# A change to a kernel

A Trainium2 kernel in raw Bass. Each change is traced through the code before it is run; then its result is given, and at the end why.

## The inputs

From the reference program:

~~~python
kernel_name = 'mk_seq_postln_d1_jaxref_r4_cf3726'
_drawn_inputs = setup_inputs
def setup_inputs(seed: int=0):
    np.random.seed(seed)
    _w = jnp.asarray
    def _L0_attn_setup():
        import jax, jax.numpy as jnp
        import numpy as np
        import math
        D_MODEL = 256
        N_HEADS = 16
        D_HEAD = D_MODEL // N_HEADS
        key = jax.random.key(seed)
        k1, k2, k3 = jax.random.split(key, 3)
        x = jax.random.normal(k1, (4, 512, D_MODEL), dtype=jnp.float32)
        s = 1.0 / math.sqrt(D_MODEL)
        W_qkv = jax.random.uniform(k2, (3 * D_MODEL, D_MODEL), jnp.float32, -s, s)
        W_proj = jax.random.uniform(k3, (D_MODEL, D_MODEL), jnp.float32, -s, s)
        return {'x': x, 'W_qkv': W_qkv, 'W_proj': W_proj}
    _L0_attn_in = _L0_attn_setup()
    def _L0_ffn_setup():
        import jax, jax.numpy as jnp
        import numpy as np
        DIM = 256
        HIDDEN = 768
        SCALE = 1.0 / 127.0
        def _dequant(w_int, dtype):
            return w_int.astype(dtype) * jnp.asarray(SCALE, dtype)
        key = jax.random.key(seed)
        k_x, k_g, k_u, k_d = jax.random.split(key, 4)
        x = jax.random.normal(k_x, (4, 512, DIM), dtype=jnp.float32)
        w_gate = jax.random.randint(k_g, (HIDDEN, DIM), -127, 128, dtype=jnp.int32)
        w_up = jax.random.randint(k_u, (HIDDEN, DIM), -127, 128, dtype=jnp.int32)
        w_down = jax.random.randint(k_d, (DIM, HIDDEN), -127, 128, dtype=jnp.int32)
        return {'x': x, 'w_gate': w_gate, 'w_up': w_up, 'w_down': w_down}
    _L0_ffn_in = _L0_ffn_setup()
    _d = {'L0_attn_x': _L0_attn_in['x'], 'L0_attn_W_qkv': _L0_attn_in['W_qkv'], 'L0_attn_W_proj': _L0_attn_in['W_proj'], 'L0_ffn_w_gate': _L0_ffn_in['w_gate'], 'L0_ffn_w_up': _L0_ffn_in['w_up'], 'L0_ffn_w_down': _L0_ffn_in['w_down']}
    _x0 = _d['L0_attn_x']
    _d['L0_attn_x'] = jax.random.normal(jax.random.fold_in(jax.random.key(seed), 1), (8, 1024, 256), dtype=_x0.dtype)
    del _x0
    return _d
def setup_inputs(seed=0):
    import zlib
    import numpy as np
    out = dict(_drawn_inputs(seed))
    spreads = {}
    factors = {}
    for name, (base, spread) in spreads.items():
        noise = np.random.default_rng([zlib.crc32(name.encode()), seed]).standard_normal(out[name].shape)
        drawn = base * np.exp(spread * noise) if base else spread * noise
        out[name] = jnp.asarray(drawn.astype(out[name].dtype))
    for name, factor in factors.items():
        out[name] = (out[name] * factor).astype(out[name].dtype)
    return out
~~~

## The kernel

This version passes the check below. Parts that the changes do not touch are left out, as marked.

~~~python
from contextlib import ExitStack
import concourse.bass as bass
from concourse import mybir
F32 = mybir.dt.float32
BF16 = mybir.dt.bfloat16
F16 = mybir.dt.float16
I32 = mybir.dt.int32
ALU = mybir.AluOpType
ACT = mybir.ActivationFunctionType
# ... lines 10 to 17 stand in the diff
    ns, nu, hg = len(slots), len(unit_items), 4
    whole = hg * sum(w for _, _, w in slots)
    pe = act = dve = pool = o_free = 0
    st_free, s_free = [0, 0, 0], [0, 0]
    pv_ready, pairs_used, parts_ready, rows_ready = {s: 0 for s in range(ahead)}, 0, 0, 0
    for turn in range(4):
# ... lines 24 to 26 left out
        while n < end or p < ns or turns or m < units_to:
# ... lines 28 to 40 left out
            start, _, what = min(ready, key=lambda c: c[1])
            pe = max(pe, start)
            if what == "st":
# ... lines 44 to 50 stand in the diff
                n, st_cols = n + 1, st_cols + w
# ... lines 52 to 57 left out
            elif what == "mT":
                order.append(("mT",))
                pe += COLS
                act = max(act, pe + PE_ACT) + COPY_ROWS
                st_free[n % 3] = act + ACT_PE
# ... lines 63 to 72 stand in the diff
                    dve += SPLIT
                    parts_ready = dve + DVE_PE
            elif what == "pv":
# ... lines 76 to 79 left out
                if p == ns or slots[p][0] != slots[p - 1][0]:
                    half = slots[p - 1][0]
# ... lines 82 to 95 left out
def block_kernel(nc, x, w_qkv, w_proj, w_gate, w_up, w_down, out):
    P = 128
    B, T, D = x.shape
    HID = w_gate.shape[0]
    H = 16
    DH = D // H
    NTOK = B * T
    CH = 512
    NCH = NTOK // CH
    TILES = CH // P
    KC = D // P
    HC = HID // P
    QT = T // P
    HG = 4
    NG = H // HG
    GROUPS = B * NG
    EPS = 1e-5
# ... lines 113 to 121 stand in the diff
    diagonal = [s for s, (half, kt, w) in enumerate(slots) if kt >= half * HQ]
    NS = len(slots)
    NE = NS * HG
    NM = HG * QT
# ... lines 126 to 134 stand in the diff
    HALF_END = [HQ - 1, NS - 1]
    AHEAD = 2
    xf = x.rearrange("b t d -> (b t) d")
# ... lines 138 to 144 stand in the diff
    a_tiles = a_dram.rearrange("(c p) d -> p c d", p=P)
    with ExitStack() as ctx:
        def sb(name, shape, dt):
            return ctx.enter_context(nc.sbuf_tensor(name, shape, dt))
        def sem(name):
            return ctx.enter_context(nc.semaphore(name))
        ps = ctx.enter_context(nc.psum_tensor("ps", [P, 8, 512], F32))
# ... lines 152 to 168 stand in the diff
        wup_b = sb("wup_b", [P, HC, D], BF16)
        wdown_b = sb("wdown_b", [P, KC, HID], BF16)
        x1 = [sb(f"x1_{i}", [P, TILES, D], F32) for i in range(2)]
# ... lines 172 to 175 left out
        with ExitStack() as early:
            def sb_early(name, shape, dt):
                return early.enter_context(nc.sbuf_tensor(name, shape, dt))
            wqkv_n = sb_early("wqkv_n", [P, 3 * KC, D], F32)
            wgate_n = sb_early("wgate_n", [P, HC, D], I32)
            wup_n = sb_early("wup_n", [P, HC, D], I32)
            wdown_n = sb_early("wdown_n", [P, KC, HID], I32)
# ... lines 183 to 197 stand in the diff
        a_sb = v_sb
        a_t = x_t[0]
# ... lines 200 to 208 left out
        w_loaded = {n: sem(f"w_loaded_{n}") for n in ("qkv", "proj", "gate", "up", "down")}
        consts_ready = sem("consts_ready")
        preset = sem("preset")
# ... lines 212 to 215 left out
        late_wt_copied = sem("late_wt_copied")
# ... lines 217 to 230 stand in the diff
        v_stored = [sem(f"v_stored{i}") for i in range(2)]
        stack_loaded = [sem(f"stack_loaded{i}") for i in range(4)]
# ... lines 233 to 235 left out
        s_free = sem("s_free")
        max_step = sem("max_step")
        max_parts_ready = sem("max_parts_ready")
        max_turned = sem("max_turned")
        max_rows_loaded = sem("max_rows_loaded")
        st_ready = sem("st_ready")
        exp_done = sem("exp_done")
# ... lines 243 to 268 left out
        out_ready = sem("out_ready")
# ... lines 270 to 275 stand in the diff
        for kc in range(KC):
# ... lines 277 to 279 left out
        for kc in range(KC):
            units.append(("proj", [wproj_n[:, r, kc * P:(kc + 1) * P] for r in range(KC)], wproj_t[:, kc, :]))
        for name, src, dst in (("gate", wgate_b, wgate_t), ("up", wup_b, wup_t)):
# ... lines 283 to 296 left out
        PAIRS_LOOPED = NCH // 2 - 1
        TURN_HI, TURN_LO = 1, 3
        PAIRS_C = NCH // 2 - 2
        def tile_cols(t):
            return slice(t * P, (t + 1) * P)
# ... lines 302 to 310 left out
        def at(b, g, per, n):
            return b * (NG * per) + (g * per + n)
# ... lines 313 to 316 left out
        def pair_use(b, g, b_last, step):
            k = [s for s in group_steps(b_last, g) if s[0] in ("max", "oT")].index(step)
            return at(b, g, NP, NU + UNITS_AHEAD + k - (UNITS_AHEAD if b_last and g == NG - 1 else 0)), k % 2
        block = ctx.enter_context(nc.Block())
# ... lines 321 to 361 stand in the diff
                sp.dma_start(a_tiles[:, bass.ds(b * QT + half * HQ, HQ), g * HG * DH:(g + 1) * HG * DH],
                             attn_sb[half][:].rearrange("p t j d -> p t (j d)")).then_inc(attn_stored[half], 16)
# ... lines 364 to 372 stand in the diff
                sp.wait_ge(v_stored[par], 16 * (NCH // 2 + 1))
# ... lines 374 to 377 left out
            sp.wait_ge(exp_done, 3 + 1)
# ... lines 379 to 421 left out
            for par in range(2):
                sp.wait_ge(out_stored[par], 16 * (NCH // 2 + 1))
        @block.gpsimd
        def _(pool):
            pool.memset(ident[:], 0.0).then_inc(consts_ready, 1)
            pool.wait_ge(consts_ready, 1)
            pool.affine_select(out=ident[:], in_=ident[:], compare_op=ALU.not_equal, fill=1.0, base=0,
# ... lines 429 to 451 stand in the diff
                                   ALU.pow).then_inc(rstd_done[ln], 1)
            def expand_v(b, g):
                pool.wait_ge(v_loaded[g % 2], 16 * (2 * b + g // 2 + 1))
                pool.sem_inc(pool_passed, 1)
                pool.tensor_copy(v_ones[g % 2][:, :, :, 0:DH],
                                 v_flat[g % 2][:].rearrange("p t (j d) -> p t j d", j=HG)).then_inc(v_expanded, 1)
# ... lines 458 to 496 left out
        def _(act):
            for u in range(0, len(early_units), 2):
# ... lines 499 to 544 stand in the diff
            copy_max_rows(1, 4)
            def exponential(n, st, pv):
                s, j = divmod(n, HG)
                w = slots[s % NS][2] * P
                act.wait_ge(st_ready, st + 1)
# ... lines 550 to 556 stand in the diff
                def copy_o(half):
                    act.wait_ge(pv_done, at(b, g, NS, RING + HALF_END[half] + 1))
                    act.wait_ge(recip_done, at(b, g, 2, 1 + half))
                    act.copy(o_sb[:], ps[:, 7, :]).then_inc(o_copied, 1)
# ... lines 561 to 571 stand in the diff
                act.wait_ge(proj_ready, 2 * c + 2)
                act.copy(a_t[:, 0, :], ps[:, 0, :]).then_inc(at_copied[0], 1)
# ... lines 574 to 608 left out
            chunk_c(NCH - 2, 0, True)
            x1_high(NCH - 1)
# ... lines 611 to 660 stand in the diff
                dve.sem_inc(attn_stored[half], 16)
            dve.wait_ge(consts_ready, 6)
# ... lines 663 to 690 stand in the diff
                    split_max(0, NU, True)
            def group_b(b, g, b_last):
                def normalise(use, pair, half):
                    turned = ps[:, 2 * pair, :].rearrange("p (t j e) -> p t j e", t=HQ, j=HG)
                    dve.wait_ge(s_ready, use + 1)
                    dve.reciprocal(recip[:, half], turned[:, :, :, DH]).then_inc(recip_done, 1)
                    dve.wait_ge(recip_done, at(b, g, 2, 1 + half + 1))
                    dve.wait_ge(attn_stored[half], at(b, g, 16, 16))
# ... lines 699 to 823 left out
        def _(pe):
            def turn_weights(unit, b, ready):
                name, tiles, dst = unit
                for n, tile in enumerate(tiles):
                    last = pe.transpose(unit_bank(unit, b)[:, tile_cols(n)], tile,
                                        ident_bf[:] if name in casts else ident[:])
                last.then_inc(ready, 1)
            pe.wait_ge(consts_ready, 2)
            pe.wait_ge(w_loaded["qkv"], 16)
            for u, unit in enumerate(early_units):
                turn_weights(unit, u, wt_ready)
# ... lines 835 to 901 stand in the diff
                    pe.wait_ge(stack_loaded[u // NU], 16 * 12)
                scores_for_max(u // NU, u, u % 2, u)
                if u < len(late_units):
                    name = late_units[u][0]
# ... lines 906 to 912 stand in the diff
                if u == NU + 1:
                    pe.wait_ge(late_wt_copied, len(late_units))
                    turn_max(1, 4)
# ... lines 916 to 922 stand in the diff
                if not first:
                    pe.wait_ge(x1_done[0], c)
                    pe.wait_ge(x1_done[1], c)
                for kc in range(KC):
                    for t in range(TILES):
                        last = pe.transpose(ps[:, kc, tile_cols(t)], a_sb[par][:, t, kc * P:(kc + 1) * P], ident[:])
                    last.then_inc(at_ready, 1)
            def project(c, tiles=range(TILES)):
                pe.wait_ge(at_copied[0], c + 1)
                pe.wait_ge(at_copied[1], c + 1)
                for t in tiles:
                    for kc in range(KC):
                        last = pe.matmul(ps[:, 2 + t // 2, (t % 2) * D:(t % 2 + 1) * D], a_t[:, kc, tile_cols(t)],
                                         wproj_t[:, kc, :], start=kc == 0, stop=kc == KC - 1)
                    if t % 2:
                        last.then_inc(proj_ready, 1)
            def group_b(b, g, b_last):
                for k, step in enumerate(group_steps(b_last, g)):
                    if b_last and g == NG - 1 and k in (6, 14):
                        project(0, (0, 1) if k == 6 else (2, 3))
# ... lines 943 to 949 stand in the diff
                    elif step[0] == "pv":
                        s = step[1]
                        half, kt, w = slots[s]
                        c0 = (max(half * HQ, kt) - half * HQ) * P
                        if s == 0:
                            pe.wait_ge(v_expanded, at(b, g, 1, 1))
                        if kt == 0:
                            pe.wait_ge(o_copied, at(b, g, 2, 1 + half))
# ... lines 958 to 1057 left out
~~~

## The check

Each version is built for the chip and then run in the instruction-level simulator with its race detector on. The run must end, and the outputs must be finite and agree with the reference within bounds. A version can fail by a data race, a semaphore race, a deadlock, NaN or inf, wrong values, a read of memory that it has not written, or a refusal by the build. The simulator fills memory that was never written with NaN and refuses most reads of bytes that still belong to an earlier tile.

## Change 1, to the kernel above

~~~diff
--- before.py
+++ after.py
@@ -10,8 +10,9 @@
 AX = mybir.AxisListType
 RING = 3
 def attention_steps(slots, diagonal, unit_items, ahead, units_from, units_to, has_next):
-    COLS, EXP, ROW_MAX, PV, TURN = 54, (50, 107), (150, 134), (110, 214), 428
-    MASK, COPY, COPY_ROWS, NORMALISE, SPLIT = 594, 478, 158, 650, 950
+    COLS, EXP, ROW_MAX, PV, TURN = 54, (60, 107), (150, 134), (150, 214), 428
+    PAIRED, ABOVE = 0.55, 90
+    MASK, COPY, COPY_ROWS, NORMALISE, SPLIT = 594, 478, 158, 650, 650
     PE_ACT, PE_DVE, ACT_PE, DVE_PE, ACT_POOL, POOL_PE = 240, 330, 150, 230, 230, 180
     ROWS_MOVED = 2700
     LEAD_ST = 0.03
@@ -44,7 +45,7 @@
                 s, j = divmod(n, hg)
                 w = slots[s % ns][2]
                 order.append(("st", s, j))
-                pe += max(w * COLS, 90)
+                pe += max(w * COLS * PAIRED, 60)
                 room = pv_end.get(s - RING, 0) + PE_ACT if j == 0 else 0
                 act = max(act, pe + PE_ACT, room) + EXP[0] + w * EXP[1]
                 st_free[n % 3] = act + ACT_PE
@@ -63,10 +64,10 @@
                 rows_ready = act + ROWS_MOVED
             elif what == "max":
                 order.append(("max", m))
-                rows, qt = unit_items[m % nu]
-                cols = len(rows) * (qt + 1)
-                pe += (cols + len(rows)) * COLS
-                dve = max(dve, pe + PE_DVE) + ROW_MAX[0] + cols * ROW_MAX[1]
+                _, qt, half = unit_items[m % nu]
+                cols = min(4, qt + 1 - 4 * half)
+                pe += cols * COLS + (ABOVE if qt // 4 == half else 0)
+                dve = max(dve, pe + PE_DVE) + ROW_MAX[0] + 2 * cols * ROW_MAX[1]
                 s_free[pairs_used % 2] = dve + DVE_PE
                 m, max_cols, pairs_used = m + 1, max_cols + cols, pairs_used + 1
                 if m == nu:
@@ -113,9 +114,14 @@
     SOFT_SCALE = 1.0 / float(DH) ** 0.5
     W_SCALE = 1.0 / 127.0
     LOWEST = -3.0e38
-    PAIRS = [(0, 0), (1, 0), (2, 0), (0, 1), (1, 1), (0, 2)]
+    HI, LO = 0, 1
+    PAIRS = [(HI, HI), (HI, LO), (LO, HI)]
     ROWS = len(PAIRS) * DH
-    ROWS_M = ROWS + 3
+    ROWS_M = ROWS + 2
+    SIDE = 64
+    MAX_UNIT = 2.0 ** 15
+    TINY = 2.0 ** -40
+    EXPONENT = 0x7F800000
     HQ = QT // 2
     slots = [(0, kt, HQ - kt) for kt in range(HQ)]
     slots += [(1, kt, min(HQ, QT - kt)) for kt in range(QT)]
@@ -126,9 +132,9 @@
     ND = len(diagonal)
     NR = NE + 1
     max_units = []
-    for j in range(0, HG, 2):
+    for p in range(HG // 2):
         for qt in range(QT - 1, QT // 2 - 1, -1):
-            max_units += [((j,), qt), ((j + 1,), qt), ((j, j + 1), QT - 1 - qt)]
+            max_units += [(p, qt, 0), (p, QT - 1 - qt, 0), (p, qt, 1)]
     NU = len(max_units)
     UNITS_AHEAD = 16
     NP = NU + 2
@@ -138,7 +144,7 @@
     of = out.rearrange("b t d -> (b t) d")
     x_tiles = xf.rearrange("(c p) d -> p c d", p=P)
     out_tiles = of.rearrange("(c p) d -> p c d", p=P)
-    qk_dram = nc.dram_tensor("qk_parts", [2, 3, D, NTOK], BF16, kind="Internal").ap()
+    qk_dram = nc.dram_tensor("qk_parts", [2, 2, D, NTOK], F16, kind="Internal").ap()
     v_dram = nc.dram_tensor("v_rows", [NTOK, D], F32, kind="Internal").ap()
     a_dram = nc.dram_tensor("attn_rows", [NTOK, D], F32, kind="Internal").ap()
     v_tiles = v_dram.rearrange("(c p) d -> p c d", p=P)
@@ -152,17 +158,29 @@
         ident = sb("ident", [P, P], F32)
         ident_bf = sb("ident_bf", [P, P], BF16)
         ident_f16 = sb("ident_f16", [P, P], F16)
-        above = sb("above", [P, P], BF16)
+        above = sb("above", [P, P + SIDE], BF16)
+        one_of_half = sb("one_of_half", [P, 2, P], BF16)
+        w_max = sb("w_max", [P, 2], F32)
+        w_max_all = sb("w_max_all", [P, 2], F32)
+        w_power = sb("w_power", [P, 2], F32)
+        w_scale = sb("w_scale", [P, 2], F32)
+        w_power_qk = sb("w_power_qk", [P, 1], F32)
+        x_max = sb("x_max", [P, NCH], F32)
+        x_max_all = sb("x_max_all", [P, NCH], F32)
+        x_bound = sb("x_bound", [P, B], F32)
+        x_power = sb("x_power", [P, B], F32)
+        x_scale = sb("x_scale", [P, B], F32)
+        qk_scale = sb("qk_scale", [P, B, 2], F32)
+        exp_scale = sb("exp_scale", [P, B], F32)
         minus_half = sb("minus_half", [P, TILES], F32)
         wqkv_t = sb("wqkv_t", [P, KC, 3 * D], F32)
         wproj_t = sb("wproj_t", [P, KC, D], F32)
         wgate_t = sb("wgate_t", [P, KC, HID], BF16)
         wup_t = sb("wup_t", [P, KC, HID], BF16)
         wdown_t = sb("wdown_t", [P, HC, D], BF16)
-        x_sb = [sb(f"x_sb{i}", [P, TILES, D], F32) for i in range(2)]
+        x_sb = [sb(f"x_sb{i}", [P, TILES, D], F32) for i in range(4)]
         x_t = [sb(f"x_t{i}", [P, KC, CH], F32) for i in range(2)]
-        parts = [sb(f"parts{i}", [P, 3, CH], BF16) for i in range(4)]
-        rest = [sb(f"rest{i}", [P, CH], F32) for i in range(2)]
+        parts = [sb(f"parts{i}", [P, 2, CH], F16) for i in range(4)]
         v_sb = [sb(f"v_sb{i}", [P, TILES, D], F32) for i in range(2)]
         wproj_n = sb("wproj_n", [P, KC, D], F32)
         wgate_b = sb("wgate_b", [P, HC, D], BF16)
@@ -183,15 +201,15 @@
         with ExitStack() as middle:
             def sb_middle(name, shape, dt):
                 return middle.enter_context(nc.sbuf_tensor(name, shape, dt))
-            q_stack = [sb_middle(f"q_stack{i}", [P, HG, T], BF16) for i in range(4)]
+            q_stack = [sb_middle(f"q_stack{i}", [P, HG // 2, T], F16) for i in range(4)]
             v_flat = [sb_middle(f"v_flat{i}", [P, QT, HG * DH], F32) for i in range(2)]
-            k_stack = [sb_middle(f"k_stack{i}", [P, HG, T], BF16) for i in range(4)]
+            k_stack = [sb_middle(f"k_stack{i}", [P, HG // 2, T], F16) for i in range(4)]
+            unit_rows = sb_middle("unit_rows", [2, HG // 2, T], F16)
             v_ones = [sb_middle(f"v_ones{i}", [P, QT, HG, 32], F32) for i in range(2)]
             probs = [sb_middle(f"probs{i}", [P, HG, CH], F32) for i in range(RING)]
-            row_max = sb_middle("row_max", [P, NM], F32)
-            max_rest = sb_middle("max_rest", [P, 2, NM], F32)
-            max_parts = sb_middle("max_parts", [P, 3, NM], BF16)
-            max_rows = sb_middle("max_rows", [3 * NM, P], BF16)
+            row_max = sb_middle("row_max", [P, 2, 2, HG // 2, QT], F32)
+            max_parts = sb_middle("max_parts", [P, 3, NM], F16)
+            max_rows = sb_middle("max_rows", [3 * NM, P], F16)
             o_sb = sb_middle("o_sb", [P, CH], F32)
             recip = sb_middle("recip", [P, 2, HQ, HG], F32)
             attn_sb = [sb_middle(f"attn_sb{i}", [P, HQ, HG, DH], F32) for i in range(2)]
@@ -217,14 +235,20 @@
         dve_passed = sem("dve_passed")
         pool_passed = sem("pool_passed")
         sp_passed = sem("sp_passed")
-        x_loaded = [sem(f"x_loaded{i}") for i in range(2)]
+        x_loaded = [sem(f"x_loaded{i}") for i in range(4)]
+        w_max_done = sem("w_max_done")
+        w_max_shared = sem("w_max_shared")
+        w_scale_step = sem("w_scale_step")
+        x_max_done = sem("x_max_done")
+        x_max_shared = sem("x_max_shared")
+        scale_step = sem("scale_step")
+        scale_ready = sem("scale_ready")
+        unit_rows_loaded = sem("unit_rows_loaded")
         xt_ready = sem("xt_ready")
         xt_copied = [sem("xt_copied_act"), sem("xt_copied_dve")]
         qk_ready = sem("qk_ready")
-        part0_done = sem("part0_done")
+        part_hi_done = sem("part_hi_done")
         qk_bank_free = sem("qk_bank_free")
-        part1_done = sem("part1_done")
-        part2_done = sem("part2_done")
         parts_stored = [sem(f"parts_stored{i}") for i in range(4)]
         v_ready = sem("v_ready")
         v_copied = [sem("v_copied_act"), sem("v_copied_dve")]
@@ -270,6 +294,8 @@
         out_stored = [sem(f"out_stored{i}") for i in range(2)]
         def bank_bf(b):
             return ps[:, b, :].bitcast(BF16)
+        def bank_flat16(b):
+            return ps[:, b, :].bitcast(F16)
         def bank_f16(b):
             return ps[:, b, :].bitcast(F16).rearrange("p (k t) -> p k t", k=KC)
         units = []
@@ -321,41 +347,47 @@
         @block.sync
         def _(sp):
             sp.dma_start(wqkv_n[:], w_qkv.rearrange("(r p) d -> p r d", p=P)).then_inc(w_loaded["qkv"], 16)
-            for c in range(2):
+            for c in range(4):
                 sp.dma_start(x_sb[c][:], x_tiles[:, c * TILES:(c + 1) * TILES, :]).then_inc(x_loaded[c], 16)
             sp.dma_start(wproj_n[:], w_proj.rearrange("(r p) d -> p r d", p=P)).then_inc(w_loaded["proj"], 16)
             sp.dma_start(wgate_n[:], w_gate.rearrange("(r p) d -> p r d", p=P)).then_inc(w_loaded["gate"], 16)
             sp.dma_start(wup_n[:], w_up.rearrange("(r p) d -> p r d", p=P)).then_inc(w_loaded["up"], 16)
             sp.dma_start(wdown_n[:], w_down.rearrange("(r p) d -> p r d", p=P)).then_inc(w_loaded["down"], 16)
-            def chunk_a(c, i, par, load):
-                if load:
+            def chunk_a(c):
+                if c + 4 < NCH:
                     sp.wait_ge(xt_ready, 2 * c + 2)
-                    sp.dma_start(x_sb[par][:], x_tiles[:, bass.ds((c + 2) * TILES, TILES), :]).then_inc(x_loaded[par], 16)
+                    sp.wait_ge(x_max_done, c + 1)
+                    sp.dma_start(x_sb[c % 4][:], x_tiles[:, (c + 4) * TILES:(c + 5) * TILES, :]
+                                 ).then_inc(x_loaded[c % 4], 16)
                 for m in range(4):
-                    sp.wait_ge(part2_done, 4 * c + 2 + m + 1)
+                    sp.wait_ge(qk_bank_free, 4 * c + 4 + m + 1)
                     sp.dma_start(
-                        qk_dram[m // 2, :, (m % 2) * P:(m % 2 + 1) * P, bass.ds(c * CH, CH)].rearrange("w r t -> r w t"),
+                        qk_dram[m // 2, :, (m % 2) * P:(m % 2 + 1) * P, c * CH:(c + 1) * CH].rearrange("w r t -> r w t"),
                         parts[m][:]).then_inc(parts_stored[m], 16)
                 sp.wait_ge(v_copied[0], c + 2)
                 sp.wait_ge(v_copied[1], c + 2)
-                sp.dma_start(v_tiles[:, bass.ds(c * TILES, TILES), :], v_sb[par][:]).then_inc(v_stored[par], 16)
-            with sp.Fori(0, PAIRS_LOOPED) as i:
-                for par in range(2):
-                    chunk_a(2 * i + par, i, par, True)
-            def load_stacks(b, g, rows=range(len(PAIRS))):
-                for r in rows:
+                sp.dma_start(v_tiles[:, c * TILES:(c + 1) * TILES, :], v_sb[c % 2][:]).then_inc(v_stored[c % 2], 16)
+            for c in range(NCH - 2):
+                chunk_a(c)
+            def load_stacks(b, g, blocks=range(len(PAIRS))):
+                for r in blocks:
                     pair = PAIRS[r]
                     for which, stack in ((0, q_stack), (1, k_stack)):
                         src = qk_dram[which, pair[which], g * HG * DH:(g + 1) * HG * DH, bass.ds(b * T, T)]
-                        sp.dma_start(stack[g][r * DH:(r + 1) * DH, :, :],
-                                     src.rearrange("(j r) t -> r j t", j=HG)).then_inc(stack_loaded[g], 16)
+                        by_side = src.rearrange("(p i r) t -> i r p t", p=HG // 2, i=2)
+                        for i in range(2):
+                            row = i * SIDE + r * DH
+                            sp.dma_start(stack[g][row:row + DH, :, :], by_side[i]).then_inc(stack_loaded[g], 16)
             def load_v(b, g):
                 sp.dma_start(v_flat[g % 2][:], v_tiles[:, bass.ds(b * QT, QT), g * HG * DH:(g + 1) * HG * DH]
                              ).then_inc(v_loaded[g % 2], 16)
             def load_max_rows(g):
-                for part in range(3):
-                    sp.dma_start(q_stack[g][ROWS + part:ROWS + part + 1, :, :].rearrange("p j (t c) -> p (j t) c", c=P),
-                                 max_rows[part * NM:(part + 1) * NM, :]).then_inc(max_rows_loaded, 16)
+                for part in range(2):
+                    for i in range(2):
+                        row = i * SIDE + ROWS + part
+                        sp.dma_start(q_stack[g][row:row + 1, :, :].rearrange("r p (t c) -> r (p t) c", c=P),
+                                     max_rows[part * NM + i * HG // 2 * QT:part * NM + (i + 1) * HG // 2 * QT, :]
+                                     ).then_inc(max_rows_loaded, 16)
             def store_attn(b, g, b_last, half):
                 sp.wait_ge(s_free, pair_use(b, g, b_last, ("oT", half))[0] + 1 + 2)
                 sp.sem_inc(sp_passed, 1)
@@ -364,9 +396,14 @@
             for m in range(4):
                 sp.wait_ge(parts_stored[m], 16 * (T // CH + 1))
             sp.wait_ge(w_cast, 3)
+            sp.wait_ge(preset, 4)
+            for g in range(4):
+                for i in range(2):
+                    row = i * SIDE + ROWS
+                    sp.dma_start(k_stack[g][row:row + 2, :, :], unit_rows[:]).then_inc(unit_rows_loaded, 16)
             for par in range(2):
                 load_stacks(0, 0, range(par, len(PAIRS), 2))
-                chunk_a(2 * PAIRS_LOOPED + par, PAIRS_LOOPED, par, False)
+                chunk_a(NCH - 2 + par)
             for m in range(4):
                 sp.wait_ge(parts_stored[m], 16 * (NCH + 1))
             for par in range(2):
@@ -429,23 +466,41 @@
                                pattern=[[-1, P]], channel_multiplier=1).then_inc(consts_ready, 1)
             pool.memset(above[:], 0.0).then_inc(consts_ready, 1)
             pool.memset(minus_half[:], -0.5)
-            pool.wait_ge(consts_ready, 3)
+            pool.memset(one_of_half[:], 0.0).then_inc(consts_ready, 1)
+            pool.wait_ge(consts_ready, 4)
             pool.affine_select(out=above[:], in_=above[:], compare_op=ALU.is_ge, fill=LOWEST,
-                               base=0, pattern=[[-1, P]], channel_multiplier=1).then_inc(consts_ready, 1)
+                               base=0, pattern=[[-1, P + SIDE]], channel_multiplier=1).then_inc(consts_ready, 1)
             pool.tensor_copy(ident_bf[:], ident[:]).then_inc(consts_ready, 1)
             pool.tensor_copy(ident_f16[:], ident[:]).then_inc(consts_ready, 1)
-            pool.wait_ge(consts_ready, 6)
+            for h in range(2):
+                for i in range(2):
+                    side = slice(i * SIDE, (i + 1) * SIDE)
+                    pool.wait_ge(consts_ready, 7 + 2 * h + i)
+                    pool.tensor_copy(one_of_half[side, h, h * SIDE:(h + 1) * SIDE],
+                                     ident[side, side]).then_inc(consts_ready, 1)
+            pool.wait_ge(consts_ready, 11)
+            def share_x_max(b):
+                pool.wait_ge(x_max_done, 2 * b + 2)
+                pool.partition_all_reduce(x_max_all[:, 2 * b:2 * b + 2], x_max[:, 2 * b:2 * b + 2], P,
+                                          bass.bass_isa.ReduceOp.max).then_inc(x_max_shared, 1)
+            pool.wait_ge(w_max_done, 2)
+            pool.partition_all_reduce(w_max_all[:], w_max[:], P, bass.bass_isa.ReduceOp.max).then_inc(w_max_shared, 1)
+            share_x_max(0)
+            share_x_max(1)
             for k, (name, n_, b_) in enumerate((("gate", wgate_n, wgate_b), ("up", wup_n, wup_b),
                                                 ("down", wdown_n, wdown_b))):
                 pool.wait_ge(w_loaded[name], 16)
                 pool.tensor_copy(b_[:], n_[:]).then_inc(w_cast, 1)
                 pool.wait_ge(w_cast, k + 1)
+            for b in range(2, B):
+                share_x_max(b)
             for i in range(2):
                 pool.memset(v_ones[i][:, :, :, DH:32], 1.0).then_inc(preset, 1)
                 pool.wait_ge(preset, i + 1)
-            for g in range(4):
-                pool.memset(k_stack[g][ROWS:ROWS_M, :, :], -1.0).then_inc(preset, 1)
-                pool.wait_ge(preset, 2 + g + 1)
+            pool.memset(max_parts[:, 2, :], 0.0).then_inc(preset, 1)
+            pool.wait_ge(preset, 3)
+            pool.memset(unit_rows[:], -MAX_UNIT).then_inc(preset, 1)
+            pool.wait_ge(preset, 4)
             def inverse_deviation(ln, step, c):
                 pool.wait_ge(step, 3 * c + 3)
                 pool.tensor_tensor(rstd[:, ln, :], var_eps[:, ln, :], minus_half[:],
@@ -499,46 +554,35 @@
                 act.wait_ge(wt_ready, u + 1)
                 act.copy(early_units[u][2], unit_bank(early_units[u], u)).then_inc(wt_copied[0], 1)
             act.sem_inc(xt_copied[0], 1)
-            act.sem_inc(part1_done, 2)
             act.sem_inc(v_copied[0], 1)
             for m in range(4):
                 act.sem_inc(parts_stored[m], 16)
-            def copy_xt(c, par):
+            def copy_xt(c):
                 act.wait_ge(xt_ready, 2 * c + 1)
                 act.wait_ge(v_ready, 2 * c + 2)
-                act.copy(x_t[par][:, 0, :], ps[:, 0, :]).then_inc(xt_copied[0], 1)
-            def part0(c, m):
+                act.copy(x_t[c % 2][:, 0, :], ps[:, 0, :]).then_inc(xt_copied[0], 1)
+            def part_hi(c, m):
                 act.wait_ge(qk_ready, 4 * c + m + 1)
                 act.wait_ge(parts_stored[m], 16 * c + 16)
-                act.copy(parts[m][:, 0, :], ps[:, 2 + m, :]).then_inc(part0_done, 1)
-            def part1(c, m):
-                act.wait_ge(qk_bank_free, 4 * c + 4 + m + 1)
-                act.copy(parts[m][:, 1, :], rest[m % 2][:]).then_inc(part1_done, 1)
-            def chunk_a(c, i, par, has_next):
-                if has_next:
-                    copy_xt(c + 1, 1 - par)
-                part0(c, 0)
-                part0(c, 1)
-                part1(c, 0)
-                part0(c, 2)
-                part1(c, 1)
-                part0(c, 3)
-                part1(c, 2)
-                part1(c, 3)
+                act.activation(parts[m][:, HI, :], ps[:, 2 + m, :], ACT.Copy,
+                               scale=qk_scale[:, c // 2, m // 2:m // 2 + 1]).then_inc(part_hi_done, 1)
+            def chunk_a(c):
+                if c + 1 < NCH:
+                    copy_xt(c + 1)
+                act.wait_ge(scale_ready, c // 2 + 1)
+                for m in range(4):
+                    part_hi(c, m)
                 act.wait_ge(v_ready, 2 * c + 4 + 1)
-                act.wait_ge(v_stored[par], 16 * i + 16)
-                act.copy(v_sb[par][:, 0:2, :].rearrange("p t d -> p (t d)"), ps[:, 6, :]).then_inc(v_copied[0], 1)
-            copy_xt(0, 0)
-            with act.Fori(0, PAIRS_LOOPED) as i:
-                for par in range(2):
-                    chunk_a(2 * i + par, i, par, True)
-            for par in range(2):
-                chunk_a(2 * PAIRS_LOOPED + par, PAIRS_LOOPED, par, par == 0)
+                act.wait_ge(v_stored[c % 2], 16 * (c // 2) + 16)
+                act.copy(v_sb[c % 2][:, 0:2, :].rearrange("p t d -> p (t d)"), ps[:, 6, :]).then_inc(v_copied[0], 1)
+            copy_xt(0)
+            for c in range(NCH):
+                chunk_a(c)
             act.sem_inc(exp_done, 3)
             act.sem_inc(o_copied, 1)
             def copy_max_rows(turned, bank):
                 act.wait_ge(max_turned, turned)
-                act.copy(max_rows[:], bank_bf(bank)[0:3 * NM, 0:P]).then_inc(exp_done, 1)
+                act.copy(max_rows[:], bank_flat16(bank)[0:3 * NM, 0:P]).then_inc(exp_done, 1)
             for u, unit in enumerate(late_units):
                 act.wait_ge(late_wt_ready, u + 1)
                 act.copy(unit[2], unit_bank(unit, 4 + u % 4)).then_inc(late_wt_copied, 1)
@@ -550,7 +594,10 @@
                 if j == 0:
                     act.wait_ge(pv_done, pv)
                 act.activation(probs[s % RING][:, j, 0:w], ps[:, 4 + n % 3, 0:w], ACT.Exp,
-                               scale=SOFT_SCALE).then_inc(exp_done, 1)
+                               scale=scale_of_batch).then_inc(exp_done, 1)
+            scale_of_batch = act.alloc_register("scale_of_batch")
+            act.wait_ge(scale_ready, B)
+            act.reg_load(scale_of_batch, exp_scale[0:1, 0:1].bitcast(I32))
             for n in range(HG * AHEAD):
                 exponential(n, n, n // HG + 1)
             def group_b(b, g, b_last):
@@ -561,11 +608,13 @@
                 for step in group_steps(b_last, g):
                     if step[0] == "st":
                         _, s, j = step
+                        if g == NG - 1 and s == NS and j == 0:
+                            act.reg_load(scale_of_batch, exp_scale[0:1, bass.ds(b + 1, 1)].bitcast(I32))
                         exponential(HG * s + j, at(b, g, NE, HG * s + j), at(b, g, NS, s + 1))
                     elif step[0] == "oC":
                         copy_o(step[1])
                     elif step[0] == "mT":
-                        act.wait_ge(max_rows_loaded, at(b, g, 48, 48))
+                        act.wait_ge(max_rows_loaded, at(b, g, 64, 64))
                         copy_max_rows(at(b, g, 1, 2), 4 + maxima_at(b_last, g) % 3)
             def copy_at(c):
                 act.wait_ge(at_ready, 2 * c + 1)
@@ -611,50 +660,77 @@
             chunk_c(NCH - 1, 1, False)
         @block.vector
         def _(dve):
+            dve.wait_ge(w_loaded["qkv"], 16)
+            for which in range(2):
+                dve.tensor_reduce(w_max[:, which:which + 1], wqkv_n[:, 2 * which:2 * which + 2, :], AX.XY, ALU.max,
+                                  apply_absolute_value=True).then_inc(w_max_done, 1)
+            def x_maximum(c):
+                dve.wait_ge(x_loaded[c % 4], 16 * (c // 4) + 16)
+                dve.tensor_reduce(x_max[:, c:c + 1], x_sb[c % 4][:], AX.XY, ALU.max,
+                                  apply_absolute_value=True).then_inc(x_max_done, 1)
+            x_maximum(0)
+            x_maximum(1)
             for u in range(1, len(early_units), 2):
                 dve.wait_ge(wt_ready, u + 1)
                 dve.tensor_copy(early_units[u][2], unit_bank(early_units[u], u)).then_inc(wt_copied[1], 1)
             dve.sem_inc(xt_copied[1], 1)
             dve.sem_inc(qk_bank_free, 4)
-            dve.sem_inc(part2_done, 2)
             dve.sem_inc(v_copied[1], 1)
             for par in range(2):
                 dve.sem_inc(v_stored[par], 16)
-            def copy_xt(c, par):
+            def copy_xt(c):
                 dve.wait_ge(xt_ready, 2 * c + 2)
                 dve.wait_ge(v_ready, 2 * c + 2)
-                dve.tensor_copy(x_t[par][:, 1, :], ps[:, 1, :]).then_inc(xt_copied[1], 1)
-            def rest_of(c, m):
-                dve.wait_ge(part0_done, 4 * c + m + 1)
-                dve.wait_ge(part1_done, 4 * c + m + 1)
-                dve.wait_ge(part2_done, 4 * c + m + 1)
-                dve.tensor_tensor(rest[m % 2][:], ps[:, 2 + m, :], parts[m][:, 0, :],
-                                  ALU.subtract).then_inc(qk_bank_free, 1)
-            def part2(c, m):
-                dve.wait_ge(part1_done, 4 * c + 2 + m + 1)
-                dve.tensor_tensor(parts[m][:, 2, :], rest[m % 2][:], parts[m][:, 1, :],
-                                  ALU.subtract).then_inc(part2_done, 1)
-            def chunk_a(c, i, par, has_next):
-                if has_next:
-                    copy_xt(c + 1, 1 - par)
-                rest_of(c, 0)
-                rest_of(c, 1)
-                part2(c, 0)
-                rest_of(c, 2)
-                part2(c, 1)
-                rest_of(c, 3)
-                part2(c, 2)
-                part2(c, 3)
+                dve.tensor_copy(x_t[c % 2][:, 1, :], ps[:, 1, :]).then_inc(xt_copied[1], 1)
+            def bits(tile):
+                return tile.bitcast(I32)
+            def power_and_inverse(power, inverse, bound, step):
+                dve.tensor_scalar(bits(power), bits(bound), EXPONENT, None, ALU.bitwise_and).then_inc(step, 1)
+                dve.tensor_scalar(bits(inverse), bits(bound), EXPONENT, EXPONENT, ALU.bitwise_and,
+                                  ALU.bitwise_xor).then_inc(step, 1)
+            def scales(b):
+                dve.wait_ge(x_max_shared, b + 1)
+                dve.scalar_tensor_tensor(out=x_bound[:, b:b + 1], in0=x_max_all[:, 2 * b:2 * b + 1], scalar=TINY,
+                                         in1=x_max_all[:, 2 * b + 1:2 * b + 2], op0=ALU.max,
+                                         op1=ALU.max).then_inc(scale_step, 1)
+                dve.wait_ge(scale_step, 3 * b + 1)
+                power_and_inverse(x_power[:, b:b + 1], x_scale[:, b:b + 1], x_bound[:, b:b + 1], scale_step)
+                dve.wait_ge(scale_step, 3 * b + 3)
+                dve.tensor_scalar(qk_scale[:, b, :], w_scale[:], x_scale[:, b:b + 1], None, ALU.mult)
+                dve.scalar_tensor_tensor(out=exp_scale[:, b:b + 1], in0=x_power[:, b:b + 1], scalar=w_power_qk[:],
+                                         in1=x_power[:, b:b + 1], op0=ALU.mult, op1=ALU.mult).then_inc(scale_ready, 1)
+            def part_lo(c, m):
+                dve.wait_ge(part_hi_done, 4 * c + m + 1)
+                dve.scalar_tensor_tensor(out=parts[m][:, LO, :], in0=ps[:, 2 + m, :],
+                                         scalar=qk_scale[:, c // 2, m // 2:m // 2 + 1], in1=parts[m][:, HI, :],
+                                         op0=ALU.mult, op1=ALU.subtract).then_inc(qk_bank_free, 1)
+            def chunk_a(c):
+                if c + 1 < NCH:
+                    copy_xt(c + 1)
+                for m in range(4):
+                    part_lo(c, m)
                 dve.wait_ge(v_ready, 2 * c + 4 + 2)
-                dve.wait_ge(v_stored[par], 16 * i + 16)
-                dve.tensor_copy(v_sb[par][:, 2:4, :].rearrange("p t d -> p (t d)"),
+                dve.wait_ge(v_stored[c % 2], 16 * (c // 2) + 16)
+                dve.tensor_copy(v_sb[c % 2][:, 2:4, :].rearrange("p t d -> p (t d)"),
                                 ps[:, 7, :]).then_inc(v_copied[1], 1)
-            copy_xt(0, 0)
-            with dve.Fori(0, PAIRS_LOOPED) as i:
-                for par in range(2):
-                    chunk_a(2 * i + par, i, par, True)
-            for par in range(2):
-                chunk_a(2 * PAIRS_LOOPED + par, PAIRS_LOOPED, par, par == 0)
+                if c % 2 == 0 and c + 2 < NCH:
+                    x_maximum(c + 2)
+                    x_maximum(c + 3)
+                if c % 2 and c + 1 < NCH:
+                    scales(c // 2 + 1)
+            copy_xt(0)
+            dve.wait_ge(w_max_shared, 1)
+            dve.tensor_scalar(w_max[:], w_max_all[:], TINY, None, ALU.max).then_inc(w_scale_step, 1)
+            dve.wait_ge(w_scale_step, 1)
+            power_and_inverse(w_power[:], w_scale[:], w_max[:], w_scale_step)
+            dve.wait_ge(w_scale_step, 3)
+            dve.tensor_scalar(w_scale[:], w_scale[:], 2.0, None, ALU.mult).then_inc(w_scale_step, 1)
+            dve.scalar_tensor_tensor(out=w_power_qk[:], in0=w_power[:, 0:1], scalar=SOFT_SCALE / 64.0,
+                                     in1=w_power[:, 1:2], op0=ALU.mult, op1=ALU.mult).then_inc(w_scale_step, 1)
+            dve.wait_ge(w_scale_step, 5)
+            scales(0)
+            for c in range(NCH):
+                chunk_a(c)
             dve.sem_inc(s_free, 2)
             dve.sem_inc(recip_done, 1)
             for half in range(2):
@@ -663,28 +739,26 @@
             def row_maxima(use, pair, u):
                 dve.wait_ge(s_ready, use + 1)
                 dve.sem_inc(dve_passed, 1)
-                rows, qt = max_units[u % NU]
-                w = (qt + 1) * P
-                by_tile = row_max[:].rearrange("p (j t) -> p j t", j=HG)
-                if len(rows) == 1:
-                    scores = ps[:, 2 * pair:2 * pair + 2, :].rearrange("p a b -> p (a b)")[:, 0:w]
-                    dve.tensor_reduce(by_tile[:, rows[0], qt:qt + 1], scores, AX.X, ALU.max).then_inc(s_free, 1)
-                else:
-                    dve.tensor_reduce(by_tile[:, rows[0]:rows[0] + 2, qt], ps[:, 2 * pair:2 * pair + 2, 0:w], AX.X,
-                                      ALU.max).then_inc(s_free, 1)
+                p, qt, half = max_units[u % NU]
+                w = min(CH, (qt + 1) * P - half * CH)
+                dve.tensor_reduce(row_max[:, half, :, p, qt], ps[:, 2 * pair:2 * pair + 2, 0:w], AX.X,
+                                  ALU.max).then_inc(s_free, 1)
             def split_max(count, uses, first=False):
                 dve.wait_ge(s_free, uses + 2)
                 if not first:
                     dve.wait_ge(max_turned, count)
-                dve.tensor_copy(max_parts[:, 0, :], row_max[:]).then_inc(max_step, 1)
-                dve.wait_ge(max_step, 4 * count + 1)
-                dve.tensor_tensor(max_rest[:, 0, :], row_max[:], max_parts[:, 0, :], ALU.subtract).then_inc(max_step, 1)
-                dve.wait_ge(max_step, 4 * count + 2)
-                dve.tensor_copy(max_parts[:, 1, :], max_rest[:, 0, :]).then_inc(max_step, 1)
-                dve.wait_ge(max_step, 4 * count + 3)
-                dve.tensor_tensor(max_rest[:, 1, :], max_rest[:, 0, :], max_parts[:, 1, :], ALU.subtract).then_inc(max_step, 1)
-                dve.wait_ge(max_step, 4 * count + 4)
-                dve.tensor_copy(max_parts[:, 2, :], max_rest[:, 1, :]).then_inc(max_parts_ready, 1)
+                long_rows = row_max[:, 0, :, :, QT // 2:QT].rearrange("p i j t -> p (i j) t")
+                dve.tensor_tensor(long_rows, long_rows,
+                                  row_max[:, 1, :, :, QT // 2:QT].rearrange("p i j t -> p (i j) t"),
+                                  ALU.max).then_inc(max_step, 1)
+                dve.wait_ge(max_step, 2 * count + 1)
+                maxima = row_max[:, 0].rearrange("p i j t -> p (i j t)")
+                dve.tensor_scalar(max_parts[:, HI, :], maxima, 1.0 / MAX_UNIT, None, ALU.mult).then_inc(max_step, 1)
+                dve.wait_ge(max_step, 2 * count + 2)
+                dve.scalar_tensor_tensor(out=max_parts[:, LO, :], in0=maxima, scalar=1.0 / MAX_UNIT,
+                                         in1=max_parts[:, HI, :], op0=ALU.mult,
+                                         op1=ALU.subtract).then_inc(max_parts_ready, 1)
+                dve.wait_ge(max_parts_ready, count + 1)
             for u in range(NU + UNITS_AHEAD):
                 row_maxima(u, u % 2, u)
                 if u == NU - 1:
@@ -835,67 +909,71 @@
             pe.wait_ge(wt_copied[0], (len(early_units) + 1) // 2)
             pe.wait_ge(wt_copied[1], len(early_units) // 2)
             pe.sem_inc(v_ready, 4)
-            def turn_x(c, i, par):
-                pe.wait_ge(x_loaded[par], 16 * i + 16)
+            def turn_x(c):
+                pe.wait_ge(x_loaded[c % 4], 16 * (c // 4) + 16)
                 for kc in range(KC):
                     pe.wait_ge(xt_copied[kc], c + 1)
                     for t in range(TILES):
-                        last = pe.transpose(ps[:, kc, tile_cols(t)], x_sb[par][:, t, kc * P:(kc + 1) * P], ident[:])
+                        last = pe.transpose(ps[:, kc, tile_cols(t)], x_sb[c % 4][:, t, kc * P:(kc + 1) * P], ident[:])
                     last.then_inc(xt_ready, 1)
-            def chunk_a(c, i, par, has_next):
-                if has_next:
-                    turn_x(c + 1, i + par, 1 - par)
+            def chunk_a(c):
+                if c + 1 < NCH:
+                    turn_x(c + 1)
                 pe.wait_ge(xt_copied[0], c + 2)
                 pe.wait_ge(xt_copied[1], c + 2)
                 for m in range(4):
                     pe.wait_ge(qk_bank_free, 4 * c + m + 1)
                     for kc in range(KC):
-                        last = pe.matmul(ps[:, 2 + m, :], wqkv_t[:, kc, m * P:(m + 1) * P], x_t[par][:, kc, :],
+                        last = pe.matmul(ps[:, 2 + m, :], wqkv_t[:, kc, m * P:(m + 1) * P], x_t[c % 2][:, kc, :],
                                          start=kc == 0, stop=kc == KC - 1)
                     last.then_inc(qk_ready, 1)
                 for k in range(2):
                     pe.wait_ge(v_copied[k], c + 1)
                     for t in (2 * k, 2 * k + 1):
                         for kc in range(KC):
-                            last = pe.matmul(ps[:, 6 + k, (t % 2) * D:(t % 2 + 1) * D], x_t[par][:, kc, tile_cols(t)],
+                            last = pe.matmul(ps[:, 6 + k, (t % 2) * D:(t % 2 + 1) * D], x_t[c % 2][:, kc, tile_cols(t)],
                                              wqkv_t[:, kc, 2 * D:3 * D], start=kc == 0, stop=kc == KC - 1)
                     last.then_inc(v_ready, 1)
-            turn_x(0, 0, 0)
-            with pe.Fori(0, PAIRS_LOOPED) as i:
-                for par in range(2):
-                    chunk_a(2 * i + par, i, par, True)
-            for par in range(2):
-                chunk_a(2 * PAIRS_LOOPED + par, PAIRS_LOOPED, par, par == 0)
+            turn_x(0)
+            for c in range(NCH):
+                chunk_a(c)
             for k in range(2):
                 pe.wait_ge(xt_copied[k], NCH + 1)
                 pe.wait_ge(v_copied[k], NCH + 1)
             pe.wait_ge(qk_bank_free, 4 * NCH + 4)
-            pe.wait_ge(preset, 6)
+            pe.wait_ge(preset, 4)
+            pe.wait_ge(consts_ready, 11)
+            pe.wait_ge(unit_rows_loaded, 16 * 8)
             pe.sem_inc(pv_done, RING)
             pe.sem_inc(proj_ready, 2)
             def scores_for_max(g, use, pair, u):
                 pe.wait_ge(s_free, use + 1)
-                rows, qt = max_units[u % NU]
-                for r, j in enumerate(rows):
-                    for k0 in range(0, (qt + 1) * P, CH):
-                        bank, w = 2 * pair + r + k0 // CH, min(CH, (qt + 1) * P - k0)
-                        held = k0 <= qt * P < k0 + w
-                        last = pe.matmul(ps[:, bank, 0:w], q_stack[g][0:ROWS, j, tile_cols(qt)],
-                                         k_stack[g][0:ROWS, j, k0:k0 + w], start=True, stop=not held)
-                        if held:
-                            last = pe.matmul(ps[:, bank, w - P:w], ident_bf[:], above[:], start=False, stop=True)
+                p, qt, half = max_units[u % NU]
+                w = min(CH, (qt + 1) * P - half * CH)
+                sides = [slice(i * SIDE, (i + 1) * SIDE) for i in range(2)]
+                on_diagonal = qt * P // CH == half
+                for i in range(2):
+                    rows = slice(i * SIDE, i * SIDE + ROWS)
+                    last = pe.matmul(ps[:, 2 * pair + i, 0:w], q_stack[g][rows, p, tile_cols(qt)],
+                                     k_stack[g][rows, p, half * CH:half * CH + w], start=True, stop=not on_diagonal)
+                if on_diagonal:
+                    for h, cols in ((0, P), (1, SIDE)):
+                        for i in range(2):
+                            last = pe.matmul(ps[:, 2 * pair + i, w - cols:w], one_of_half[sides[i], h, :],
+                                             above[sides[i], i * SIDE:i * SIDE + cols], start=False, stop=h == 1)
                 last.then_inc(s_ready, 1)
             def turn_max(ready, bank):
                 pe.wait_ge(max_parts_ready, ready)
-                pe.transpose(bank_bf(bank)[0:3 * NM, 0:P], max_parts[:].rearrange("p a m -> p (a m)"),
-                             ident_bf[:]).then_inc(max_turned, 1)
+                pe.transpose(bank_flat16(bank)[0:3 * NM, 0:P], max_parts[:].rearrange("p a m -> p (a m)"),
+                             ident_f16[:]).then_inc(max_turned, 1)
             def scores(g, n, before):
                 s, j = divmod(n, HG)
                 half, kt, w = slots[s]
                 q0 = max(half * HQ, kt) * P
                 pe.wait_ge(exp_done, before + 1 + 3)
-                pe.matmul(ps[:, 4 + n % 3, 0:w * P], k_stack[g][0:ROWS_M, j, tile_cols(kt)],
-                          q_stack[g][0:ROWS_M, j, q0:q0 + w * P], start=True, stop=True).then_inc(st_ready, 1)
+                rows, p = slice((j % 2) * SIDE, (j % 2) * SIDE + ROWS_M), j // 2
+                pe.matmul(ps[:, 4 + n % 3, 0:w * P], k_stack[g][rows, p, tile_cols(kt)],
+                          q_stack[g][rows, p, q0:q0 + w * P], start=True, stop=True).then_inc(st_ready, 1)
             first_scores = NU + UNITS_AHEAD - HG * AHEAD
             for u in range(NU + UNITS_AHEAD):
                 if u % NU == 0:
@@ -906,7 +984,7 @@
                     pe.wait_ge(w_loaded[name], 16)
                     if name in casts:
                         pe.wait_ge(w_cast, casts[name])
-                        pe.wait_ge(consts_ready, 5)
+                        pe.wait_ge(consts_ready, 6)
                     if u >= 4:
                         pe.wait_ge(late_wt_copied, u - 3)
                     turn_weights(late_units[u], 4 + u % 4, late_wt_ready)
@@ -916,7 +994,7 @@
                 if u >= first_scores:
                     n = u - first_scores
                     if n == 0:
-                        pe.wait_ge(max_rows_loaded, 48)
+                        pe.wait_ge(max_rows_loaded, 64)
                     scores(0, n, bank_use(0, 0, False, n - 3))
             def turn_attn(c, i, par, first=False):
                 pe.wait_ge(xa_loaded[par], 32 * i + 32)
@@ -943,7 +1021,7 @@
                     if step[0] == "st":
                         _, s, j = step
                         if s == NS and j == 0:
-                            pe.wait_ge(max_rows_loaded, at(b, g, 48, 96))
+                            pe.wait_ge(max_rows_loaded, at(b, g, 64, 128))
                         n = HG * s + j
                         scores((g + s // NS) % NG, n % NE, maxima_use(b, g, b_last) if n == maxima_at(b_last, g)
                                else bank_use(b, g, b_last, n - 3))
~~~

### Trace

1. Hunks in order.
 - Planner: cost numbers, and `unit_items` read as `(_, qt, half)`.
 - Constants: three pairs, ROWS=48, ROWS_M=50, SIDE=64, MAX_UNIT=2^15; `max_units` becomes (p, qt, half).
 - Buffers: fp16 `qk_parts`, `above` widened, `one_of_half`, the scale tiles, four `x_sb`, two-part `parts`, halved stacks, `unit_rows`, new `row_max`; `rest` and `max_rest` go.
 - Semaphores: x_loaded[4], the w and x maximum/scale ones, `part_hi_done`.
 - SP: unrolled chunks, side loads, `unit_rows` copies.
 - Pool: consts up to 11, all-reduces, presets up to 4.
 - ACT: scaled hi part, register scale.
 - DVE: maxima, scales, lo part, new `split_max`.
 - PE: two-sided maxima and scores, fp16 transpose.

2. Unit count. Two p times four qt times 3 gives NU=24; the old list was also 2·4·3=24, so NP, UNITS_AHEAD and the pair parity stand. Planner columns now total 72 against the old 144. The pacing lines 24 to 40 are left out, so how that total is used cannot be settled here.

3. Space. `x_sb` adds 2·4096 B; `rest` frees 4096 B and `parts` 4096 B. The stacks halve from 64 KiB to 32 KiB, and `unit_rows` adds 4 KiB. The total falls. The middle region overlays the early one: `q_stack` takes 0 to 16K, `v_flat` 16 to 20K, `k_stack[0]` 20 to 24K over wqkv_n..wdown_n. Does a load land before the new DVE read of `wqkv_n`? Pool waits `w_max_done` 2 before the casts, and SP waits `w_cast` 3 before the stack loads, which closes it. The casts' own reads of the other three tiles are covered by the same wait. Pool's `unit_rows`, `v_ones` and `max_parts` memsets lie beyond 24K.

4. consts_ready. ident 1, select 2, above 3, one_of_half 4, select above 5, ident_bf 6, ident_f16 7, then waits 7,8,9,10 each followed by a copy, to 11. PE needs ident_bf at 6 and waits 6; masks and `ident_f16` wait 11. The waits are aligned.

5. x chunks. SP reloads `x_sb[c % 4]` after `xt_ready` 2c+2 and `x_max_done` c+1, so both readers are finished. DVE at c=0 takes maxima 2 and 3 (preloaded). At c=2 it takes 4 and 5: `x_loaded[0]` must be 32, issued by SP chunk 0, and 5 by SP chunk 1, which needs only `x_max_done` 2 and SP's finished chunk 0. At c=12 it takes 14 and 15, loaded by SP chunks 10 and 11. SP chunk 11 follows chunk 10's store, which needs `v_copied` 12, met when ACT and DVE have finished chunk 10. No cycle.

6. Scales. DVE posts `scale_step` 1, 2, 3 per batch and waits 3b+1 and 3b+3. Chunk 1 ends with `scales(1)`, waiting on `x_max_shared` 2; Pool gets there once `x_max_done` is 4, reached in chunk 0. ACT chunk 2 wants `scale_ready` 2. The last is `scales(7)` in chunk 13, and Pool's later shares follow casts whose loads were issued up front. The w counter goes 1, 3, 4, 5 with matching waits. `qk_scale` has no increment of its own. Is ACT's read covered? The next DVE instruction posts `scale_ready`; the Trainium skill gives VectorE a strict FIFO queue and says one intervening DVE op removes the stale read. DVE's own read comes after `part_hi_done`. That closes, with a small doubt about the detector's model.

7. Scale values. Masking gives the power of two p; the XOR gives 2/p. Hence `qk_scale` = 8/(px·pw) and the product of two is 64/(px²·pwq·pwk), undone by SOFT_SCALE/64. The bound |q'| < 256·4·8 = 8192 fits fp16. With x peaks between 4 and 8 and w just under 1/16, q' is near 64q. Row maximum over 2^15 is at most 2^15, and times -32768 it returns exactly. The lo·lo product dropped is about 2^-22 relative. All finite.

8. Parts. ACT writes HI after `parts_stored` 16c+16; DVE writes LO after `part_hi_done` 4c+m+1 and posts `qk_bank_free`. For c=0, m=0, SP waits 5 and DVE's preset of 4 plus one gives 5. PE for chunk 1, m=0 waits 5 too, and for chunk 15, m=3 it waits 64 = 4+60. Both readers are ordered before the overwrite. The final wait 68 fits.

9. Stacks. Three blocks, two tensors and two sides make 12 DMAs, and PE waits 16·12. The preload splits into blocks 0,2 and 1. `unit_rows_loaded` reaches 4·2·16=128, which PE waits for. The max rows are 4·16=64, matching waits 64 and 128. Source rows part·32+16i follow the `row_max` order (i, p, t), and head 2p+i agrees with `by_side` and with `j % 2`, `j // 2`.

10. Maxima matmuls. Unit (0,7,0): w=512, no mask. Unit (0,3,0): w=512, masked. Unit (0,7,1): columns 512..1023, masked; unit (0,4,1): w=128. For h=0, side 1 reads `above[64:128, 64:192]`, masking c>r in rows 0..63 over 128 columns. For h=1 it reads 64 columns for rows 64..127. The products with zero use finite bf16 -3e38, so no NaN. Could two row tiles hit one bank? Side 0 writes bank 2·pair and side 1 bank 2·pair+1, in every matmul. Scores rotate banks 4 to 6 behind `exp_done`. Starts 0 and 64 are tile starts the Trainium skill allows.

11. `split_max`. Half 1 is written only for qt 4..7, and only those are read. `max_step` gives 1, 2 then 3, 4, waits 2·count+1 and +2. Part 2 of `max_parts` is zeroed at preset 3 and PE waits 4, so the 96-row transpose reads written bytes.

12. Register scale. ACT loads it after `scale_ready` 8 and reloads `b + 1` at g=NG-1, s=NS, before the next batch's first exponential. Steps with s≥NS belong to the next group, so older slots are already issued. Within the loop b+1 stays at most 7. Whether a register holding fp32 bits is accepted as `scale` is a builder matter that no printed line contradicts.

13. Weighing. No printed count, bank or index fails. The riskiest new access is the unsignalled `qk_scale` write read by ACT, closed by the `scale_ready` increment on the following DVE instruction. Remaining doubts are the unseen pacing lines and builder acceptance of the register scale and the all-reduce. The forecast is a pass.

Verdict before the run: it passes the check (chance of passing: 75 in 100).

### Result

The version passed the check. It also gave the right result on a Trainium2 chip.

## Why change 1 passed

A near version failed with a data race:

~~~text
RaceCondition: Single-core race (core 0)
WRITE(row_max) without proper synchronization with prior op READ(row_max) which is DVE instruction #188, but this WRITE is only synchronized with DVE instructions through #187.
Prior Instruction I-3745 : DVE TensorScalarPtr wait:S[max_step]>=2 out=[dt.float16@max_parts_set+32:[[96, 128], [1, 32]]] in=[dt.float32@row_max_set:[[64, 128], [1, 32]], 0.000030517578125, dt.float16@max_parts_set:[[96, 128], [1, 32]]] op0=AluOpType.mult reverse0=False op1=AluOpType.subtract reverse1=False apply_transpose=False is_tensor_scalar_addr=False is_scalar_tensor_tensor=True is_tensor_tensor_scan=False negate_second_output=False  update:S[max_parts_ready]++1
[cut]
~~~

From that version to this one:

~~~diff
--- before.py
+++ after.py
@@ -759,4 +759,5 @@
                                          in1=max_parts[:, HI, :], op0=ALU.mult,
                                          op1=ALU.subtract).then_inc(max_parts_ready, 1)
+                dve.wait_ge(max_parts_ready, count + 1)
             for u in range(NU + UNITS_AHEAD):
                 row_maxima(u, u % 2, u)
~~~

The easiest place to break is the reuse of `row_max`. The last `scalar_tensor_tensor` of `split_max` reads it through `maxima`. The following `row_maxima` overwrites part of it by `tensor_reduce`. The line that keeps them apart is `dve.wait_ge(max_parts_ready, count + 1)`.

The near version lacks only that line. Its message names the reader: it waits on `max_step` 2, so `count` is 0, reads 32 elements per partition of `row_max_set` (the 64 in its pattern is the row step) and posts `max_parts_ready`. The write is synchronised through DVE #187, and the reader is #188. The writer is not named. It is likely the reduce at u=24, straight after `split_max(0, NU, True)`. That reduce waits only on `s_ready`, and PE first waits on `max_parts_ready` in `turn_max(1, 4)` at u=`NU + 1`, after it has issued the scores of unit 24.

Before this change the last reader of `row_max` was the subtract into `max_rest`, and `dve.wait_ge(max_step, 4 * count + 2)` waited for it inside `split_max`. The rewrite moved the last read to the final instruction.

The deciding rule comes from the message: queue order on DVE does not count as synchronisation for overwriting what an earlier DVE instruction reads.

The trace in hindsight. The forecast was right, but no step decided this risk. Step 11 checks `max_step`, the written halves and the preset, and never tests the next overwrite of `row_max` or names the added wait.

Step 5 is false: chunk 1 "needs only `x_max_done` 2 and SP's finished chunk 0". It also waits `xt_ready` 2·1+2=4, which PE's `turn_x(1)` supplies, so there is still no cycle.

Step 7 is false: "times -32768 it returns exactly". Two fp16 parts carry about 22 bits against fp32's 24. Only the scaling is exact.

The pass settles the doubts of steps 12 and 13 about the register scale and the all-reduce, and the detector doubt of step 6. Steps 2 and 12 rested partly on left-out lines (pacing, and the `Fori` range for the bound on `b + 1`).

To carry over. When a rewritten chain of VectorE instructions moves the last read of a reused tile to its final instruction, check that the writing engine is synchronised through that instruction, by a wait that covers it or an explicit drain, before the next write of the tile, on the same engine too.
